# A change to a kernel

A Trainium2 kernel in raw Bass. Each change is traced through the code before it is run; then its result is given, and at the end why.

## The inputs

From the reference program:

~~~python
kernel_name = 'mk_decoder_postln_d1_seqx_r8_62f7e4'
~~~

The reference program's inputs, by name, type and shape:

~~~text
x: float32 [32, 128, 128]
ctx_1024: float32 [32, 128, 128]
mask_BxS2_ik1: int32 [32, 128]
L0_attn_ln1_g: float32 [128]
L0_attn_ln1_b: float32 [128]
L0_attn_ln2_g: float32 [128]
L0_attn_ln2_b: float32 [128]
L0_attn_ln3_g: float32 [128]
L0_attn_ln3_b: float32 [128]
L0_attn_w_pot: float32 [128, 2]
L0_attn_b_pot: float32 [2]
L0_attn_w_bk: float32 [2, 128]
L0_attn_b_bk: float32 [128]
L0_attn_w_qkv: float32 [128, 1536]
L0_attn_b_qkv: float32 [1536]
L0_attn_w_out: float32 [512, 128]
L0_attn_b_out: float32 [128]
L0_attn_w_ff1: float32 [128, 512]
L0_attn_b_ff1: float32 [512]
L0_attn_w_ff2: float32 [512, 128]
L0_attn_b_ff2: float32 [128]
L0_xattn_Wq: float32 [128, 128]
L0_xattn_bq: float32 [128]
L0_xattn_Wk: float32 [128, 128]
L0_xattn_bk: float32 [128]
L0_xattn_Wv: float32 [128, 128]
L0_xattn_bv: float32 [128]
L0_xattn_Wo: float32 [128, 128]
L0_xattn_bo: float32 [128]
L0_ffn_Wr: float32 [8, 128]
L0_ffn_W1: float32 [8, 512, 128]
L0_ffn_b1: float32 [8, 512]
L0_ffn_W2: float32 [8, 128, 512]
L0_ffn_b2: float32 [8, 128]
~~~

## The kernel

This version passes the check below. Parts that the changes do not touch are left out, as marked.

~~~python
from contextlib import ExitStack
import numpy as np
import concourse.bass as bass
from concourse import mybir
F32 = mybir.dt.float32
BF16 = mybir.dt.bfloat16
U32 = mybir.dt.uint32
F32R = mybir.dt.float32r
I32 = mybir.dt.int32
ALU = mybir.AluOpType
ACT = mybir.ActivationFunctionType
AX = mybir.AxisListType
P = 128
SEQS = 32
T = 4
G = SEQS // T
GT = T * P
HEADS, HD = 8, 64
PAIRS = HEADS // 2
XH, XD = 16, 8
XC = XH // 4
FF = 512
FC = FF // P
EXP = 8
# ... lines 25 to 30 stand in the diff
MASKED = -100.0
CL = 8
# ... lines 33 to 61 left out
def bass_decoder(nc, A):
    ctx = ExitStack()
    with ctx:
        def sb(name, shape, dt=F32):
            return ctx.enter_context(nc.sbuf_tensor(name, shape, dt))
        def sem(name):
            return ctx.enter_context(nc.semaphore(name))
# ... lines 69 to 73 left out
        after = sb("after", [P, P])
# ... lines 75 to 79 left out
        mask_i = sb("mask_i", [P, GT], I32)
        mask_b = sb("mask_b", [P, GT], BF16)
# ... lines 82 to 89 left out
        w_bk_bc = sb("w_bk_bc", [P, 2, P])
        b_bk_bc = sb("b_bk_bc", [P, P])
# ... lines 92 to 98 stand in the diff
        w_ff1 = sb("w_ff1", [P, FF])
        b_ff1, bg_ff1 = sb("b_ff1", [P, FC]), sb("bg_ff1", [P, FC])
# ... lines 101 to 110 left out
        w1_t = sb("w1_t", [P, EXP, FF + FC])
# ... lines 112 to 114 left out
        iota_t = sb("iota_t", [1, TILES])
        counts = sb("counts", [P, EXP])
# ... lines 117 to 125 stand in the diff
        n_tiles_i = sb("n_tiles_i", [P, EXP], I32)
        n_tiles = sb("n_tiles", [P, EXP])
# ... lines 128 to 130 left out
        tab_f = sb("tab_f", [1, 2, TILES])
        tab = sb("tab", [1, 2, TILES], I32)
# ... lines 133 to 135 left out
        vpad = sb("vpad", [P, T, XH, 32])
        negmax = [sb(f"negmax{n}", [P, 4, 32]) for n in range(2)]
# ... lines 138 to 144 stand in the diff
        zpot_row = sb("zpot_row", [2, SEQS * P])
        zpot_seq = sb("zpot_seq", [2 * SEQS, P])
# ... lines 147 to 158 left out
        S = sb("S", [2 * SEQS, CN + 1, 4])
# ... lines 160 to 169 left out
        frac = sb("frac", [2 * SEQS, 2, P])
        neg_id = sb("neg_id", [SEQS, SEQS])
# ... lines 172 to 177 stand in the diff
        xqT = sb("xqT", [P, GT])
        x1 = sb("x1", [P, T, P])
# ... lines 180 to 184 left out
        xnT = sb("xnT", [P, GT])
# ... lines 186 to 189 left out
        qT, kT = sb("qT", [P, PAIRS, GT]), sb("kT", [P, PAIRS, GT])
# ... lines 191 to 195 left out
        at = [mix[:, 1, n * GT * 2:(n + 1) * GT * 2].rearrange("p (r a n) -> p r a n", r=2, a=PAIRS)
              for n in range(2)]
        hebT = [sb(f"hebT{n}", [P, PAIRS, P]) for n in range(2)]
        hT = sb("hT", [P, FC, GT])
        ctxT = sb("ctxT", [P, GT])
        xa = sb("xa", [P, T, P])
        xab = sb("xab", [P, T, P])
        high, low = sb("high", [P, GT], F32R), sb("low", [P, GT], F32R)
        qr, kr = sb("qr", [P, XC, GT], F32R), sb("kr", [P, XC, GT], F32R)
        qm = [sb(f"qm{n}", [P, XC, P], F32R) for n in range(2)]
        cT = [sb(f"cT{n}", [P, XC, P]) for n in range(2)]
# ... lines 207 to 213 stand in the diff
        top_f = sb("top_f", [P, T, TOPK])
        onehot = sb("onehot", [P, T, TOPK, EXP], BF16)
# ... lines 216 to 220 left out
        picked = sb("picked", [P, T, TOPK, EXP])
        slot_f = sb("slot_f", [P, T, TOPK])
        slot_u = sb("slot_u", [P, T, TOPK], U32)
        xt = [xn[:, n, :] for n in range(UNROLL)]
        xtT = [xnT[:, n * P:(n + 1) * P] for n in range(2)]
        w1c = [qT[:, :, :].rearrange("p a n -> p (a n)")[:, n * (FF + FC):(n + 1) * (FF + FC)]
# ... lines 227 to 233 stand in the diff
            "p (t k n) -> p t k n", t=T, k=TOPK) for m in range(4)]
        acc = [x1, x1b, xbk, cumg]
# ... lines 236 to 239 left out
        out_tiles = [x2, xb]
# ... lines 241 to 250 left out
        pool_const = sem("pool_const")
# ... lines 252 to 272 left out
        xn_ready = sem("xn_ready")
# ... lines 274 to 276 left out
        negmax_ready = sem("negmax_ready")
        rsum_ready = sem("rsum_ready")
# ... lines 279 to 288 stand in the diff
        x_in = [sem(f"x_in{n}") for n in range(UNROLL)]
        home_in = [sem(f"home_in{n}") for n in range(2 * UNROLL)]
# ... lines 291 to 300 left out
        dve_held, pool_held, sp_held, act_held = (
            sem("dve_held"), sem("pool_held"), sem("sp_held"), sem("act_held"))
# ... lines 303 to 311 stand in the diff
        def take(pe, g, name):
# ... lines 313 to 315 left out
        def filled(eng, g, name):
            b = BANK[name]
            eng.wait_ge(full[b], nth(g, name) + 1)
            return bank[b]
        def drained(eng, g, name):
            eng.wait_ge(free[BANK[name]], nth(g, name) + 2)
        def settled(eng, g, name):
            b = BANK[name]
            eng.wait_ge(free[b], g * PER_GROUP[b] + (FIRST[b] + 1))
        def pad(eng, experts):
            for e in experts:
# ... lines 327 to 333 stand in the diff
        PRE_LOADS = [
            (w_pot[:, :], A["w_pot"]), (b_pot[:, :], A["b_pot"]),
            (ln1_g[:, :], A["ln1_g"]), (ln1_b[:, :], A["ln1_b"]), (ident[:, :], A["ident"]),
            (antid[:, :], A["antid"]), (fold_id[:, :], A["fold_id"]),
        ]
        LOADS = [
            (tri[:, :], A["tri"]), (after[:, :], A["after"]), (future[:, :], A["future"]),
            (pos_only[:, :], A["pos_only"]),
            (ln2_g[:, :], A["ln2_g"]), (ln2_b[:, :], A["ln2_b"]),
            (ln3_g[:, :], A["ln3_g"]), (ln3_b[:, :], A["ln3_b"]),
            (w_bk_bc[:, 0, :], A["w_bk"][0:1, :].broadcast_to([P, P])),
            (w_bk_bc[:, 1, :], A["w_bk"][1:2, :].broadcast_to([P, P])),
            (b_bk_bc[:, :], A["b_bk"].broadcast_to([P, P])),
            (w_qkv[:, :], A["w_qkv"]), (b_qk[:, :], A["b_qk"]), (b_v_row[:, :], A["b_v"]),
            (w_out[:, :, :], A["w_out"]), (b_out_bc[:, :], A["b_out"].broadcast_to([P, P])),
            (w_ff1[:, :], A["w_ff1"]), (b_ff1[:, :], A["b_ff1"]), (w_ff2[:, :, :], A["w_ff2"]),
            (b_ff2_bc[:, :], A["b_ff2"].broadcast_to([P, P])),
            (wq_t[:, :], A["wq_t"]), (wk_t[:, :], A["wk_t"]),
            (bq_col[:, :], A["bq"]), (bk_col[:, :], A["bk"]),
            (q_ones[:, :], A["q_ones"]), (k_ones[:, :], A["k_ones"]),
            (place[:, :, :], A["place"]),
# ... lines 355 to 362 stand in the diff
            (w1_t[:, :, :], A["w1_t"]), (w2_t[:, :, :, :], A["w2_t"]),
            (b2_bc[:, :, :], A["b2"].unsqueeze(0).broadcast_to([P, EXP, P])),
        ]
        @block.sync
        def _(sp):
            for dst, src in PRE_LOADS:
                sp.dma_start(dst, src).then_inc(pre_loaded, 16)
            for q in range(4):
                part = slice(q * 2 * GT, (q + 1) * 2 * GT)
                sp.dma_start(xT_all[:, part], A["xT"][:, part]).then_inc(xT_loaded[q], 16)
            for q in range(4):
                sp.dma_start(x_all[:, 8 * q:8 * q + 8, :],
# ... lines 375 to 382 stand in the diff
            sp.wait_ge(green_ready, 1)
            sp.dma_start(ctxT[:, :], A["ctxT"][:, 0:GT]).then_inc(ctx_loaded, 16)
            load_mask(0)
            with sp.Fori(0, G - 1) as g:
# ... lines 387 to 401 stand in the diff
            pad(sp, range(0, EXP, 2))
            sp.wait_ge(table_ready, 1)
            rows = [row_of(n) for n in range(UNROLL)]
            sp.wait_ge(padded, 16 * EXP)
            sp.wait_ge(scattered, 16 * SEQS * TOPK)
# ... lines 407 to 421 stand in the diff
                row = row_of(n)
                row_in(n, n, row)
                home_of(n, row, None)
            with sp.Fori(0, TILES // (2 * UNROLL) - 1) as i:
                for n in range(2 * UNROLL):
                    j = i * (2 * UNROLL) + (2 * UNROLL + n)
                    row = row_of(j)
                    row_in(j, n, row)
                    home_of(n, row, i * 32 + (16 + 16 * (n // UNROLL)))
            for n in range(UNROLL):
                sp.wait_ge(y_out[n], 16 * (TILES // UNROLL))
            both = ys[0:SEQS * P * TOPK, :].rearrange("(s p k) n -> p s (k n)", p=P, k=TOPK)
            def rows_back(g, n):
                sp.wait_ge(combined, g * T + T)
                sp.sem_inc(sp_held, 1)
                sp.dma_start(two_rows[n].rearrange("p t k n -> p t (k n)"), both[:, bass.ds(g * T, T), :]
                             ).then_inc(y_back[n], 16)
            def store(g, n):
                sp.wait_ge(outc_ready, g + 1 + 4)
                sp.sem_inc(sp_held, 1)
                sp.dma_start(A["out"][:, bass.ds(g * T, T), :], out_tiles[n][:, :, :]).then_inc(stored[n], 16)
# ... lines 443 to 453 left out
        def _(act):
            for n in range(G):
                act.wait_ge(zrow_mm, n + 1)
                nc.scalar.activation(zpot_row[:, n * GT:(n + 1) * GT], bank[n % 2][0:2, :],
                                     ACT.Copy).then_inc(zrow_copied, 1)
# ... lines 459 to 474 left out
            def drain(g, name, dst, func=ACT.Copy, bias=None, scale=1.0, src=None):
# ... lines 476 to 505 left out
            with act.Fori(0, G) as g:
# ... lines 507 to 523 left out
                for t in range(T):
                    for i in range(4):
                        drain(g, f"st{t}i{i}", pT[t % 2][:, i, :, :].rearrange("p c n -> p (c n)"), ACT.Exp)
                    drain(g, f"xpv{t}", cT[t % 2][:, :, :].rearrange("p c n -> p (c n)"))
                    if t < 2:
# ... lines 529 to 534 stand in the diff
            act.wait_ge(ends_ready, 1)
            pad(act, range(1, EXP, 2))
            act.sem_inc(gelu_done, 2)
            def gelu(j, n):
                act.wait_ge(h_mm, j + 1 + 2)
                act.wait_ge(y_mm, j + 1)
                for c in range(FC):
                    ins = nc.scalar.activation(hx[n][:, c, :], bank[2 + n][:, c * P:(c + 1) * P], ACT.Gelu,
                                               bias=w1c[n][:, FF + c:FF + c + 1])
                ins.then_inc(gelu_done, 1)
            in_turn = 6 * UNROLL
            with act.Fori(0, TILES // in_turn) as i:
                for n in range(in_turn):
                    gelu(i * in_turn + n, n % 2)
            def first_part(g, m, turns):
# ... lines 550 to 552 left out
                act.sem_inc(act_held, 1)
                for t in range(T):
                    ins = nc.scalar.activation(part[n][:, t, :], two_rows[m][:, t, 0, :], ACT.Copy,
                                               scale=gate_all[:, bass.ds(g * T + t, 1), 0])
# ... lines 557 to 576 left out
        def _(pool):
            nc.gpsimd.memset(ones[:, :], 1.0).then_inc(pool_const, 1)
            nc.gpsimd.memset(mean_w[:, :], 1.0 / P).then_inc(pool_const, 1)
            nc.gpsimd.memset(minus_half[:, :], -0.5).then_inc(pool_const, 1)
# ... lines 581 to 592 stand in the diff
            nc.gpsimd.memset(vpad[:, :, :, XD:XD + 1], 1.0).then_inc(pool_const, 1)
            pool.wait_ge(mv1_ready, 1)
# ... lines 595 to 605 left out
            nc.gpsimd.tensor_copy(place_r[:, :, :], place[:, :, :]).then_inc(folded, 1)
# ... lines 607 to 613 left out
            pool.sem_inc(pool_held, 1)
            nc.gpsimd.tensor_scalar(w_qkv[:, :], w_qkv[:, :], ln2_g[:, 0:1], None, ALU.mult).then_inc(folded, 1)
            nc.gpsimd.tensor_scalar(w_ff1[:, :], w_ff1[:, :], ln3_g[:, 0:1], None, ALU.mult).then_inc(folded, 1)
# ... lines 617 to 623 stand in the diff
                pool.sem_inc(pool_held, 1)
                nc.gpsimd.tensor_scalar(vare[:, t:t + 1], mv[:, t, 1:2], EPS, None, ALU.add
# ... lines 626 to 629 left out
            def first_sums(k):
                nc.gpsimd.tensor_tensor(
                    xbk[:, :, :], x_all[:, bass.ds(k * T, T), :],
                    b_bk_bc[:, :].unsqueeze(1).broadcast_to([P, T, P]), ALU.add).then_inc(xbk_ready, 1)
                nc.gpsimd.tensor_tensor(
                    cumg[:, :, :], gamma[:, bass.ds(k * T, T)].unsqueeze(2).broadcast_to([P, T, P]),
                    tri[:, :].unsqueeze(1).broadcast_to([P, T, P]), ALU.mult).then_inc(cumg_ready, 1)
            def masks(k):
                pool.wait_ge(mask_loaded, k * 16 + 16)
                pool.sem_inc(pool_held, 1)
                nc.gpsimd.tensor_copy(mask_b[:, :], mask_i[:, :]).then_inc(maskb_ready, 1)
            def residuals(k):
                nc.gpsimd.tensor_tensor(
                    x1b[:, :, :], x1[:, :, :],
                    b_out_bc[:, :].unsqueeze(1).broadcast_to([P, T, P]), ALU.add).then_inc(x1b_ready, 1)
                nc.gpsimd.tensor_tensor(
                    xf[:, :, :], x_all[:, bass.ds(k * T, T), :],
                    b_ff2_bc[:, :].unsqueeze(1).broadcast_to([P, T, P]), ALU.add).then_inc(xf_ready, 1)
            first_sums(0)
            masks(0)
# ... lines 650 to 661 stand in the diff
                first_sums(g + 1)
                pool.wait_ge(xf_ready, g + 1)
# ... lines 664 to 668 left out
                    ln_scale(g, LNA, t)
                pool.wait_ge(xn_ready, ln_nth(g, LNA, T - 1) + 1)
# ... lines 671 to 677 stand in the diff
                for t in range(T):
                    ln_scale(g, LNB, t)
# ... lines 680 to 704 stand in the diff
                    results_out(i * (2 * UNROLL) + n, n, i * 16 + 16)
            def first_sum(g, m):
# ... lines 707 to 709 left out
                pool.sem_inc(pool_held, 1)
                nc.gpsimd.tensor_tensor(acc[m][:, :, :], part[n][:, :, :], x_all[:, bass.ds(g * T, T), :],
                                        ALU.add).then_inc(sum0_ready, 1)
            def last_scale(g, m):
                pool.wait_ge(mvc_ready, g * T + T)
                pool.sem_inc(pool_held, 1)
# ... lines 716 to 724 left out
                pool.sem_inc(pool_held, 1)
                nc.gpsimd.tensor_scalar(shiftc[m][:, :], shiftc[m][:, :], -1.0, None, ALU.mult
                                        ).then_inc(rstdc_ready, 1)
            pool.sem_inc(sum0_ready, 2)
            pool.sem_inc(outc_ready, 4)
# ... lines 730 to 738 left out
        @block.vector
        def _(dve):
# ... lines 741 to 747 stand in the diff
                                    ).then_inc(lnb_ready, 1)
            dve.wait_ge(wmean_mm, 1)
# ... lines 750 to 764 left out
            nc.vector.tensor_tensor(
                zpot[:, :, :], bank[4][:, 0:2 * SEQS].rearrange("p (a s) -> p a s", a=2),
                rstd1[:, :].unsqueeze(1).broadcast_to([P, 2, SEQS]), ALU.mult).then_inc(zlink, 1)
# ... lines 768 to 791 left out
            rows = 2 * SEQS
            link(nc.vector.tensor_copy(d_row[:, :, :].rearrange("p a n -> p (a n)"), bank[5][0:rows, 0:2 * P]))
# ... lines 794 to 797 left out
            for j in range(CL):
                y1 = Y[:, j + 1, :, :, :]
                side(nc.vector.tensor_tensor(
                    Ya[:, :, :, :].rearrange("p a b c -> p (a b) c"), y1.rearrange("p a b c -> p (a b) c"),
                    dre[:, :, j].unsqueeze(1).broadcast_to([rows, 4, CN]), ALU.mult))
                link(nc.vector.tensor_tensor(
                    Yb[:, :, :, :], y1[:, :, ::-1, :],
                    dim[:, :, :, j].unsqueeze(1).broadcast_to([rows, 2, 2, CN]), ALU.mult))
# ... lines 806 to 817 left out
            link(nc.vector.tensor_tensor(Cs[:, :, :], Cf, crec[:, :].unsqueeze(2).broadcast_to([rows, CN, 16]),
                                         ALU.mult))
            for c in range(CN - 1):
                link(nc.vector.tensor_tensor(
                    Sp[:, :, :], Cs[:, c, :].rearrange("p (o n) -> p o n", o=4),
                    S[:, c, :].unsqueeze(1).broadcast_to([rows, 4, 4]), ALU.mult))
# ... lines 824 to 830 left out
            for Sx, Zx, Px in ((Sa, Z, Pr), (Sb, Zb, Pi)):
                link(nc.vector.tensor_tensor(
                    Zx[:, :, :, :].rearrange("p j n c -> p j (n c)"), Yf,
                    Sx[:, :, :, :].rearrange("p a b c -> p (a b c)").unsqueeze(1).broadcast_to(
                        [rows, CL + 1, 4 * CN]), ALU.mult))
# ... lines 836 to 875 left out
            def ln_stats(g, stage, t, src):
                dve.wait_ge(sum_ready, ln_nth(g, stage, t) + 1)
                nc.vector.bn_stats(stats[:, t, :], src).then_inc(bn_ready, 1)
            def ln_moments(g, stage, t):
                dve.wait_ge(bn_ready, ln_nth(g, stage, t) + 1)
                dve.sem_inc(dve_held, 1)
                nc.vector.bn_aggr(mv[:, t, :], stats[:, t, :]).then_inc(mv_ready, 1)
            def ln_apply(g, stage, t, src, dst):
                dve.wait_ge(rstd_ready, ln_nth(g, stage, t) + 1)
                nc.vector.tensor_scalar(dst, src, mv[:, t, 0:1], rstd[:, t:t + 1], ALU.subtract,
                                        ALU.mult).then_inc(xn_ready, 1)
# ... lines 887 to 937 left out
            dve.sem_inc(xb_free, 1)
# ... lines 939 to 946 left out
            with dve.Fori(0, G) as g:
                def heb_sum(t):
# ... lines 949 to 954 left out
                    dve.sem_inc(sum_ready, 1)
# ... lines 956 to 971 left out
                def residual_stats(stage, name, t, src):
                    drained(dve, g, name)
                    dve.sem_inc(sum_ready, 1)
# ... lines 975 to 982 left out
                def maxima(t):
# ... lines 984 to 991 left out
                    nc.vector.tensor_tensor(
                        qm[t % 2][:, :, :], b[:, 0:P].unsqueeze(1).broadcast_to([P, XC, P]),
                        qr[:, :, t * P:(t + 1) * P].bitcast(F32), ALU.add).then_inc(free[BANK[f"mT{t}"]], 1)
                def normalise(t):
# ... lines 996 to 999 left out
                    nc.vector.tensor_tensor(
                        cx[:, t, :, :], heads[:, :, 0:XD],
                        rsum[:, t, :].unsqueeze(2).broadcast_to([P, XH, XD]), ALU.mult
# ... lines 1003 to 1016 left out
                for t in range(T + 2):
                    if t < T:
                        residual(f"xo{t}", x2[:, t, :], xab[:, t, :])
                    if 0 <= t - 1 < T:
                        residual_stats(LNB, f"xo{t - 1}", t - 1, x2[:, t - 1, :])
# ... lines 1022 to 1027 stand in the diff
                decayed(g, 0)
                b = filled(dve, g, "rl")
# ... lines 1030 to 1032 left out
                dve.sem_inc(dve_held, 1)
# ... lines 1034 to 1037 left out
                dve.sem_inc(dve_held, 1)
# ... lines 1039 to 1044 left out
                nc.vector.tensor_copy(top_f[:, :, :], top_i[:, :, 0:TOPK]).then_inc(route_link, 1)
                dve.wait_ge(route_link, g * 6 + 3)
                nc.vector.tensor_tensor(
                    onehot[:, :, :, :].rearrange("p t k e -> p (t k) e"),
                    iota_e[:, :].unsqueeze(1).broadcast_to([P, T * TOPK, EXP]),
                    top_f[:, :, :].rearrange("p t k -> p (t k)").unsqueeze(2).broadcast_to(
                        [P, T * TOPK, EXP]), ALU.is_equal).then_inc(route_link, 1)
# ... lines 1052 to 1058 left out
                nc.vector.reciprocal(gate_all[:, bass.ds(g * T, T), 0], wsum[:, :])
                nc.vector.reciprocal(wrec[:, :], wsum[:, :]).then_inc(route_link, 1)
                dve.wait_ge(route_link, g * 6 + 6)
                nc.vector.tensor_tensor(gate_all[:, bass.ds(g * T, T), 1], ratio[:, :], wrec[:, :], ALU.mult)
                keys_low(g, g + 1)
                b = filled(dve, g, "rank")
                nc.vector.tensor_tensor(
                    places[:, :, :], b[:, 0:T * EXP].rearrange("p (t e) -> p t e", t=T),
                    counts[:, :].unsqueeze(1).broadcast_to([P, T, EXP]), ALU.add).then_inc(places_ready, 1)
# ... lines 1068 to 1070 left out
                for k in range(TOPK):
                    ins = nc.vector.tensor_tensor(picked[:, :, k, :], onehot[:, :, k, :], places[:, :, :],
                                                  ALU.mult)
                ins.then_inc(places_ready, 1)
                dve.wait_ge(places_ready, g * 3 + 2)
# ... lines 1076 to 1082 stand in the diff
                tl[0] += 1
                ins.then_inc(table_link, 1)
# ... lines 1085 to 1092 left out
            tlink(nc.vector.tensor_scalar(step_rows[:, :], n_tiles[:, :], -float(P), float(REGION), ALU.mult,
# ... lines 1094 to 1098 left out
            tlink(nc.vector.tensor_tensor(
                begun, iota_t[:, :].unsqueeze(1).broadcast_to([1, EXP - 1, TILES]),
                starts[:, 1:EXP].unsqueeze(2).broadcast_to([1, EXP - 1, TILES]), ALU.is_ge))
            tlink(nc.vector.tensor_tensor(
                begun_w, begun,
                step_rows[0:1, 0:EXP - 1].unsqueeze(2).broadcast_to([1, EXP - 1, TILES]), ALU.mult))
# ... lines 1105 to 1111 left out
            dve.sem_inc(turned_copied, 2)
            dve.sem_inc(y_added, 2)
            dve.sem_inc(combined, 4 * T)
            for n in range(2):
                dve.sem_inc(stored[n], 1)
# ... lines 1117 to 1120 left out
            def weights(j, n):
                e = dve.value_load(tab[0:1, 0, bass.ds(j, 1)], min_val=0, max_val=EXP - 1)
                dve.wait_ge(gelu_done, j + 1)
                nc.vector.tensor_copy(w1c[n], w1_t[:, bass.ds(e, 1), :].rearrange("p a n -> p (a n)")
                                      ).then_inc(w1_in, 1)
            def results(j, i, n):
                e = dve.value_load(tab[0:1, 0, bass.ds(j, 1)], min_val=0, max_val=EXP - 1)
# ... lines 1128 to 1130 left out
                nc.vector.tensor_tensor(ysb[n], bank[4 + n % 2][:, 0:P],
                                        b2_bc[:, bass.ds(e, 1), :].rearrange("p a n -> p (a n)"), ALU.add
# ... lines 1133 to 1143 left out
            with dve.Fori(0, TILES // UNROLL - 2) as i:
# ... lines 1145 to 1148 left out
            for n in range(UNROLL):
                j = TILES - UNROLL + n
                if j + 2 < TILES:
                    turned_rows(j + 2, n % 2)
                    weights(j + 2, n % 2)
                results(j, TILES // UNROLL - 2, n)
            def combine(g, m):
                n = m % 2
                dve.wait_ge(sum0_ready, g + 1 + 2)
                for t in range(T):
                    nc.vector.scalar_tensor_tensor(
                        out=acc[m][:, t, :], in0=two_rows[m][:, t, 1, :],
                        scalar=gate_all[:, bass.ds(g * T + t, 1), 1],
# ... lines 1162 to 1165 left out
                for t in range(T):
                    dve.wait_ge(bnc_ready, g * T + t + 1)
                    dve.sem_inc(dve_held, 1)
# ... lines 1169 to 1171 left out
                    combine(i * 4 + m, m)
        @block.tensor
# ... lines 1174 to 1180 stand in the diff
            mm(bank[3][:, 0:2], lnb_cols[:, 0, :], w_pot[:, :], start=True, stop=False)
            mm(bank[3][:, 0:2], ones[0:1, :], b_pot[:, :], start=False, stop=True).then_inc(potbias_mm, 1)
            pe.wait_ge(wpotc_ready, 1)
            for n in range(G):
# ... lines 1185 to 1188 left out
                mm(bank[n % 2][0:2, :], w_potc[:, :], xT_all[:, n * GT:(n + 1) * GT], start=True,
# ... lines 1190 to 1204 left out
            mm(bank[2][:, :], lnb_cols[:, 1, :], w_qkv[:, 2 * FF:3 * FF], start=True, stop=False)
            mm(bank[2][:, :], ones[0:1, :], b_v_row[:, :], start=False, stop=True).then_inc(bias_mm, 1)
# ... lines 1207 to 1219 left out
            for b in range(NB):
                pe.sem_inc(free[b], 1)
# ... lines 1222 to 1225 left out
            def spin(b, n, first=0):
                for _ in range(n):
                    mm(b[:, tile(first).start:], ident_b[:, :],
                       future_b[:, :].unsqueeze(1).broadcast_to([P, T - first, P]), start=True, stop=True)
            def turn(g, name, stage, src, spins=(0, 0, 0, 0)):
                b = take(pe, g, name)
                for t in range(T):
                    spin(b, spins[t], t)
                    pe.wait_ge(xn_ready, ln_nth(g, stage, t) + 1)
# ... lines 1235 to 1257 left out
            def keys(g, p):
                wide(g, f"k{p}", w_qkv[:, FF + p * P:FF + (p + 1) * P], xqT[:, :])
            def values(g, t):
                wide(g, f"v{t}", xqT[:, tile(t)], w_qkv[:, 2 * FF:3 * FF])
# ... lines 1262 to 1266 left out
            def scores(g, t):
# ... lines 1268 to 1270 left out
                for p in range(PAIRS):
                    for r in range(2):
                        rows = slice(HD * r, HD * r + HD)
                        ins = mm(halves[r][:, tile(p)], kT[rows, p, tile(t)], qT[rows, p, tile(t)],
# ... lines 1275 to 1312 left out
            with pe.Fori(0, G) as g:
# ... lines 1314 to 1364 left out
                def max_scores(t):
# ... lines 1366 to 1373 left out
                    for c in range(XC):
                        for i in range(4):
                            rows = slice(32 * i, 32 * i + 32)
# ... lines 1377 to 1387 left out
                def key_scores(t):
                    drained(pe, g, f"mT{t}")
                    b = [take(pe, g, f"st{t}i{i}") for i in range(4)]
                    for c in range(XC):
                        for i in range(4):
                            rows = slice(32 * i, 32 * i + 32)
# ... lines 1394 to 1454 left out
                for t in range(T - 1):
                    later = T - 1 - t
                    mm(b[:, (t + 1) * EXP:T * EXP], ones_b[:, :],
                       chosen[:, t, :].unsqueeze(1).broadcast_to([P, later, EXP]), start=False, stop=True,
                       skip_group_check=True)
                for t in range(T):
                    ins = mm(b[:, T * EXP:T * EXP + EXP], ones_b[:, :], chosen[:, t, :], start=(t == 0),
# ... lines 1462 to 1468 left out
            pe.sem_inc(turned, UNROLL)
            pe.sem_inc(h_mm, 2)
            pe.sem_inc(y_mm, 2)
            def turn_rows(j, i, n):
                pe.wait_ge(x_in[n], i * 16 + 16)
                pe.wait_ge(turned_copied, j + 1)
                nc.tensor.transpose(bank[n % 2][:, 0:P], xt[n], ident[:, :]).then_inc(turned, 1)
# ... lines 1476 to 1483 left out
            def outputs(j, n):
                e = pe.value_load(tab[0:1, 0, bass.ds(j, 1)], min_val=0, max_val=EXP - 1)
                pe.wait_ge(gelu_done, j + 1 + 2)
                pe.wait_ge(y_added, j + 1)
                for c in range(FC):
                    ins = mm(bank[4 + n % 2][:, 0:P], hx[n % 2][:, c, :],
                             w2_t[:, bass.ds(e, 1), c, :].rearrange("p a n -> p (a n)"), start=(c == 0),
# ... lines 1491 to 1495 left out
            with pe.Fori(0, TILES // UNROLL - 1) as i:
# ... lines 1497 to 1501 left out
            for n in range(UNROLL):
                j = TILES - UNROLL + n
                if j + 2 < TILES:
                    turn_rows(j + 2, (j + 2) // UNROLL, (j + 2) % UNROLL)
                if j + 1 < TILES:
                    hidden(j + 1, n + 1)
                outputs(j, n)
def host_layout(inp):
    f = {k: np.asarray(v) for k, v in inp.items()}
    i128 = np.arange(P)
    c = np.ascontiguousarray
    head, d = np.divmod(np.arange(32), XD)
    place = np.zeros((XC, 32, 4, 4, 32), np.float32)
    for which, copies in enumerate(((0, 1), (2,), (0, 2), (1,))):
        for n in copies:
            place[:, np.arange(32), which, head, n * XD + d] = 1.0
    row_one = np.zeros((4, 32, XC), np.float32)
    row_one[:, 24, :] = 1.0
    k_one = np.zeros((4, 32, XC), np.float32)
    for n in range(XC):
        k_one[:, 28 + n, n] = 1.0
    pos = np.zeros((P, 4, 32), np.float32)
    pos[:, :, 24] = MASKED
    b = f["L0_attn_b_qkv"]
    return {
        "x": c(f["x"].transpose(1, 0, 2)), "xT": c(f["x"].reshape(SEQS * P, P).T),
        "ctxT": c(f["ctx_1024"].reshape(SEQS * P, P).T), "mask": c(f["mask_BxS2_ik1"].reshape(1, -1)),
        "w_pot": f["L0_attn_w_pot"], "b_pot": f["L0_attn_b_pot"].reshape(1, 2),
        "ln1_g": f["L0_attn_ln1_g"].reshape(P, 1), "ln1_b": f["L0_attn_ln1_b"].reshape(P, 1),
        "ln2_g": f["L0_attn_ln2_g"].reshape(P, 1), "ln2_b": f["L0_attn_ln2_b"].reshape(P, 1),
        "ln3_g": f["L0_attn_ln3_g"].reshape(P, 1), "ln3_b": f["L0_attn_ln3_b"].reshape(P, 1),
        "ident": np.eye(P, dtype=np.float32), "antid": c(np.eye(P, dtype=np.float32)[::-1]),
        "tri": (i128[:, None] <= i128[None, :]).astype(np.float32),
        "after": (i128[:, None] > i128[None, :]).astype(np.float32),
        "future": (i128[None, :] < i128[:, None]).astype(np.float32) * np.float32(FAR),
        "pos_only": pos.reshape(P, P), "place": place.reshape(P, 4, P),
        "fold_id": c(np.tile(np.eye(SEQS, dtype=np.float32), (2, 1))),
        "w_bk": f["L0_attn_w_bk"], "b_bk": f["L0_attn_b_bk"].reshape(1, P),
        "w_qkv": f["L0_attn_w_qkv"], "b_qk": c(b[:2 * FF].reshape(2 * PAIRS, P).T),
        "b_v": c(b[2 * FF:].reshape(1, FF)),
        "w_out": c(f["L0_attn_w_out"].reshape(PAIRS, P, P).transpose(1, 0, 2)),
        "b_out": f["L0_attn_b_out"].reshape(1, P),
        "w_ff1": f["L0_attn_w_ff1"], "b_ff1": c(f["L0_attn_b_ff1"].reshape(FC, P).T),
        "w_ff2": c(f["L0_attn_w_ff2"].reshape(FC, P, P).transpose(1, 0, 2)),
        "b_ff2": f["L0_attn_b_ff2"].reshape(1, P),
        "wq_t": c(f["L0_xattn_Wq"].T), "wk_t": c(f["L0_xattn_Wk"].T),
        "bq": f["L0_xattn_bq"].reshape(P, 1), "bk": f["L0_xattn_bk"].reshape(P, 1),
        "q_ones": row_one.reshape(P, XC), "k_ones": k_one.reshape(P, XC),
        "wv_t": c(f["L0_xattn_Wv"].T), "wo_t": c(f["L0_xattn_Wo"].T),
        "bv": f["L0_xattn_bv"].reshape(P, 1), "bo": f["L0_xattn_bo"].reshape(1, P),
        "wr_t": c(f["L0_ffn_Wr"].T),
        "w1_t": c(np.concatenate([f["L0_ffn_W1"].transpose(2, 0, 1),
                                  f["L0_ffn_b1"].reshape(EXP, FC, P).transpose(2, 0, 1)], axis=2)),
        "w2_t": c(f["L0_ffn_W2"].reshape(EXP, P, FC, P).transpose(3, 0, 2, 1)),
# ... lines 1556 to 1563 stand in the diff
def kernel(**inputs):
    import concourse.bacc as bacc
    from concourse.bass_utils import run_bass_kernel_spmd
    arrays = {"in_" + k: np.ascontiguousarray(v) for k, v in host_layout(inputs).items()}
    nc = bacc.Bacc("TRN2", target_bir_lowering=False, num_devices=1)
    A = {k[3:]: nc.dram_tensor(k, v.shape, mybir.dt.from_np(v.dtype), kind="ExternalInput").ap()
         for k, v in arrays.items()}
    A["out"] = nc.dram_tensor("out", (P, SEQS, P), F32, kind="ExternalOutput").ap()
    bass_decoder(nc, A)
    r = run_bass_kernel_spmd(nc, [arrays], core_ids=[0])
    return np.ascontiguousarray(r.results[0]["out"].transpose(1, 0, 2))
~~~

## The check

Each version is built for the chip and then run in the instruction-level simulator with its race detector on. The run must end, and the outputs must be finite and agree with the reference within bounds. A version can fail by a data race, a semaphore race, a deadlock, NaN or inf, wrong values, a read of memory that it has not written, or a refusal by the build. The simulator fills memory that was never written with NaN and refuses most reads of bytes that still belong to an earlier tile.

## Change 1, to the kernel above

~~~diff
--- before.py
+++ after.py
@@ -25,6 +25,7 @@
 TOPK = 2
 TILES = SEQS * TOPK + EXP
 UNROLL = 4
+RW = P + 4
 REGION = (SEQS + TILES - SEQS * TOPK + 1) * P
 ETA, DT, GAMMA_FLOOR, EPS = 0.1, 0.01, 0.1, 1e-5
 XSCALE = XD ** -0.5
@@ -92,7 +93,6 @@
         w_qkv = sb("w_qkv", [P, 3 * HEADS * HD])
         b_qk = sb("b_qk", [P, 2 * PAIRS])
         bg_qk = sb("bg_qk", [P, 2 * PAIRS])
-        b_v_row = sb("b_v_row", [1, FF])
         bg_v = sb("bg_v", [P, FF])
         w_out = sb("w_out", [P, PAIRS, P])
         b_out_bc = sb("b_out_bc", [P, P])
@@ -117,9 +117,9 @@
         slot_base = sb("slot_base", [P, EXP])
         tri_b = sb("tri_b", [P, P], BF16)
         ones_b = sb("ones_b", [P, P], BF16)
-        zeros = sb("zeros", [P, P])
+        pad_rows = sb("pad_rows", [P, RW])
+        xb_rows = [sb(f"xb_rows{k}", [P, T, RW]) for k in range(TOPK)]
         home_all = sb("home_all", [P, SEQS, TOPK], U32)
-        home_now = sb("home_now", [P, T, TOPK], U32)
         gate_all = sb("gate_all", [P, SEQS, TOPK])
         n_rows = sb("n_rows", [P, EXP])
         n_rows_i = sb("n_rows_i", [P, EXP], I32)
@@ -138,7 +138,6 @@
         group_ctx, ctx = ctx, ctx.enter_context(ExitStack())
         xT_all = sb("xT_all", [P, SEQS * P])
         future = sb("future", [P, P])
-        place = sb("place", [P, 4, P])
         st1 = sb("st1", [P, SEQS, 6])
         mv1 = sb("mv1", [P, SEQS, 2])
         rstd1 = sb("rstd1", [P, SEQS])
@@ -172,6 +171,7 @@
         fold_id = sb("fold_id", [2 * SEQS, SEQS])
         den = sb("den", [P, 2, SEQS])
         ga, gb = sb("ga", [P, SEQS]), sb("gb", [P, SEQS])
+        place, b_v_row = sb("place", [P, 4, P]), sb("b_v_row", [1, FF])
         ctx.close()
         ctx = group_ctx
         xbk = sb("xbk", [P, T, P])
@@ -207,7 +207,7 @@
         rsum = sb("rsum", [P, T, XH])
         cx = sb("cx", [P, T, XH, XD])
         cxT = sb("cxT", [P, GT])
-        xb = sb("xb", [P, T, P])
+        xb = xb_rows[0][:, :, 0:P]
         top8 = sb("top8", [P, T, 8])
         lg = sb("lg", [P, T, EXP])
         top_i = sb("top_i", [P, T, 8], U32)
@@ -227,7 +227,7 @@
                for n in range(2)]
         hx = [hT[:, :, n * P:(n + 1) * P] for n in range(2)]
         ysb = [xa[:, n, :] for n in range(UNROLL)]
-        home = sb("home", [P, 2 * UNROLL], U32)
+        home = sb("home", [P, 2 * UNROLL, RW - P])
         begun, begun_w = (kT[0:1, n, 0:(EXP - 1) * TILES].rearrange("p (e j) -> p e j", e=EXP - 1)
                           for n in range(2))
         two_rows = [mix[:, m // 2, m % 2 * 2 * GT:(m % 2 + 1) * 2 * GT].rearrange(
@@ -279,10 +279,7 @@
         below_ready, ratio_ready, route_link = sem("below_ready"), sem("ratio_ready"), sem("route_link")
         places_ready = sem("places_ready")
         chosen_ready, slot_ready = sem("chosen_ready"), sem("slot_ready")
-        xkept = sem("xkept")
-        home_free = sem("home_free")
-        spare_filled, home_copied, home_scattered = (
-            sem("spare_filled"), sem("home_copied"), sem("home_scattered"))
+        xkept, xb_copied = sem("xkept"), sem("xb_copied")
         scattered, xb_free = sem("scattered"), sem("xb_free")
         table_link, table_ready = sem("table_link"), sem("table_ready")
         padded, ends_ready = sem("padded"), sem("ends_ready")
@@ -303,9 +300,8 @@
         part_ready, sum0_ready = sem("part_ready"), sem("sum0_ready")
         LN3, LN2, LNA, LNB = range(4)
         NLN = 4 * T
-        xs = nc.dram_tensor("expert_in", (EXP * REGION, P), F32, kind="Internal").ap()
-        homes = nc.dram_tensor("expert_home", (EXP * REGION + GT * TOPK, 1), U32, kind="Internal").ap()
-        ys = nc.dram_tensor("expert_out", (SEQS * P * TOPK + EXP * REGION, P), F32, kind="Internal").ap()
+        xs = nc.dram_tensor("expert_in", (EXP * REGION, RW), F32, kind="Internal").ap()
+        ys = nc.dram_tensor("expert_out", (SEQS * P * TOPK + P, P), F32, kind="Internal").ap()
         def nth(g, name):
             b = BANK[name]
             return NTH_FIRST[name] if g is None else g * PER_GROUP[b] + (FIRST[b] + NTH[name])
@@ -327,7 +323,7 @@
                 n_pad = 1 if e < EXP - 1 else TILES - SEQS * TOPK + 1
                 end = eng.value_load(ends_i[0:1, e:e + 1], min_val=e * REGION, max_val=e * REGION + SEQS * P)
                 eng.dma_start(xs[bass.ds(end, n_pad * P), :].rearrange("(a p) n -> p a n", p=P),
-                              zeros[:, :].unsqueeze(1).broadcast_to([P, n_pad, P])).then_inc(padded, 16)
+                              pad_rows[:, :].unsqueeze(1).broadcast_to([P, n_pad, RW])).then_inc(padded, 16)
         def ln_nth(g, stage, t):
             return t if g is None else g * NLN + (T + stage * T + t)
         block = ctx.enter_context(nc.Block())
@@ -355,8 +351,7 @@
             (wv_t[:, :], A["wv_t"]), (wo_t[:, :], A["wo_t"]), (bv_col[:, :], A["bv"]),
             (bo_row[:, :], A["bo"]), (wr_t[:, :], A["wr_t"]),
             (iota_e[:, :], A["iota_e"].broadcast_to([P, EXP])), (iota_t[:, :], A["iota_t"]),
-            (home_all[:, :, :], A["home"]), (home_now[:, :, :], A["home"][:, 0:T, :]),
-            (slot_u[:, :, :], A["no_slot"]),
+            (home_all[:, :, :], A["home"]), (pad_rows[:, :].bitcast(U32), A["pad_rows"]),
             (slot_base[:, :], A["slot_base"].broadcast_to([P, EXP])),
         ]
         EXPERT_LOADS = [
@@ -375,8 +370,6 @@
                              A["x"][:, 8 * q:8 * q + 8, :]).then_inc(x_loaded[q], 16)
             for dst, src in LOADS:
                 sp.dma_start(dst, src).then_inc(weights_loaded, 16)
-            sp.dma_start(homes[0:EXP * REGION, :].rearrange("(p n) a -> p (n a)", p=P), A["spare"].rearrange("(p n) a -> p (n a)", p=P)
-                         ).then_inc(spare_filled, 16)
             def load_mask(at):
                 sp.dma_start(mask_i[0:P:32, :], A["mask"][:, bass.ds(at, GT)].broadcast_to([4, GT])
                              ).then_inc(mask_loaded, 16)
@@ -387,15 +380,11 @@
                 filled(sp, g, "cv")
                 sp.dma_start(ctxT[:, :], A["ctxT"][:, bass.ds(g * GT + GT, GT)]).then_inc(ctx_loaded, 16)
                 load_mask(g * GT + GT)
-                sp.wait_ge(home_scattered, g * (16 * T * TOPK) + 16 * T * TOPK)
-                sp.sem_inc(home_free, 1)
                 sp.wait_ge(scattered, g * (16 * T * TOPK) + 16 * T * TOPK)
                 sp.sem_inc(xb_free, 1)
             filled(sp, G - 1, "cv")
             sp.dma_start(ctxT[:, :], A["ctxT"][:, 0:GT]).then_inc(ctx_loaded, 16)
             load_mask(0)
-            sp.wait_ge(home_scattered, 16 * SEQS * TOPK)
-            sp.sem_inc(home_free, 1)
             def row_of(j):
                 return sp.value_load(tab[0:1, 1, bass.ds(j, 1)], min_val=0, max_val=EXP * REGION - P)
             sp.wait_ge(ends_ready, 1)
@@ -407,15 +396,14 @@
             def row_in(j, n, row):
                 sp.wait_ge(turned, j + 1)
                 sp.sem_inc(sp_held, 1)
-                sp.dma_start(xt[n % UNROLL], xs[bass.ds(row, P), :]).then_inc(x_in[n % UNROLL], 16)
+                sp.dma_start(xt[n % UNROLL], xs[bass.ds(row, P), 0:P]).then_inc(x_in[n % UNROLL], 16)
             def home_of(n, row, pace):
                 if pace is not None:
                     sp.wait_ge(y_out[n % UNROLL], pace)
                     sp.sem_inc(sp_held, 1)
-                sp.dma_start(home[:, n:n + 1], homes[bass.ds(row, P), :]).then_inc(home_in[n], 16)
+                sp.dma_start(home[:, n, :], xs[bass.ds(row, P), P:RW]).then_inc(home_in[n], 16)
             for n in range(UNROLL):
                 row_in(n, n, rows[n])
-            sp.wait_ge(home_scattered, 16 * (SEQS + T) * TOPK)
             for n in range(UNROLL):
                 home_of(n, rows[n], None)
             for n in range(UNROLL, 2 * UNROLL):
@@ -529,6 +517,8 @@
                         queries(g, 2 + t)
                 drain(g, "cxT", cxT[:, :])
                 drain(g, "xbT", xnT[:, :])
+                act.wait_ge(xn_ready, ln_nth(g, LNB, T - 1) + 1)
+                nc.scalar.activation(xb_rows[1][:, :, 0:P], xb[:, :, :], ACT.Copy).then_inc(xb_copied, 1)
                 act.wait_ge(below_ready, g + 1)
                 nc.scalar.activation(ratio[:, :], below[:, :], ACT.Exp).then_inc(ratio_ready, 1)
                 keys_high(g, g + 1)
@@ -581,12 +571,13 @@
             nc.gpsimd.memset(Y[:, 0:2, :, :, :], 0.0).then_inc(pool_const, 1)
             nc.gpsimd.memset(S[:, 0, :], 0.0).then_inc(pool_const, 1)
             nc.gpsimd.memset(vpad[:, :, :, :], 0.0).then_inc(pool_const, 1)
-            nc.gpsimd.memset(zeros[:, :], 0.0).then_inc(pool_const, 1)
             nc.gpsimd.memset(ones_b[:, :], 1.0).then_inc(pool_const, 1)
+            for k in range(TOPK):
+                nc.gpsimd.memset(xb_rows[k][:, :, P:RW], 0.0).then_inc(pool_const, 1)
             for n in range(2):
                 nc.gpsimd.memset(negmax[n][:, :, :], 0.0).then_inc(pool_const, 1)
             nc.gpsimd.memset(mask_i[:, :], 0).then_inc(pool_const, 1)
-            pool.wait_ge(pool_const, 11)
+            pool.wait_ge(pool_const, 12)
             nc.gpsimd.memset(Y[:, 0, 0, 0, :], 1.0).then_inc(pool_const, 1)
             nc.gpsimd.memset(Y[:, 1, 1, 0, :], 1.0).then_inc(pool_const, 1)
             nc.gpsimd.memset(S[:, 0, 2:3], 1.0).then_inc(pool_const, 1)
@@ -617,7 +608,6 @@
             pool.wait_ge(green_ready, 1)
             for q in range(4):
                 pool.wait_ge(x_loaded[q], 16)
-            pool.wait_ge(spare_filled, 16)
             def ln_scale(g, stage, t):
                 n = ln_nth(g, stage, t)
                 pool.wait_ge(mv_ready, n + 1)
@@ -650,12 +640,6 @@
             for t in range(T):
                 ln_scale(None, LN2, t)
             residuals(0)
-            def homes_out():
-                for t in range(T):
-                    for k in range(TOPK):
-                        nc.gpsimd.indirect_dma_start(
-                            homes[:, :], bass.IndirectOffsetOnAxis(ap=slot_u[:, t, k:k + 1], axis=0),
-                            home_now[:, t, k:k + 1], None).then_inc(home_scattered, 16)
             with pool.Fori(0, G) as g:
                 for t in range(T):
                     ln_scale(g, LN3, t)
@@ -671,7 +655,6 @@
                 nc.gpsimd.tensor_tensor(
                     xab[:, :, :], xa[:, :, :],
                     bo_bc[:, :].unsqueeze(1).broadcast_to([P, T, P]), ALU.add).then_inc(xab_ready, 1)
-                homes_out()
                 filled(pool, g, "cv")
                 masks(g + 1)
                 residuals(g + 1)
@@ -680,25 +663,22 @@
                 pool.wait_ge(xn_ready, ln_nth(g, LNB, T - 1) + 1)
                 pool.sem_inc(pool_held, 1)
                 nc.gpsimd.tensor_copy(x_all[:, bass.ds(g * T, T), :], xb[:, :, :]).then_inc(xkept, 1)
-                pool.wait_ge(home_free, g + 1)
+                pool.wait_ge(slot_ready, g + 1)
+                pool.wait_ge(xb_copied, g + 1)
                 pool.sem_inc(pool_held, 1)
-                nc.gpsimd.tensor_copy(home_now[:, :, :], home_all[:, bass.ds(g * T, T), :]
-                                      ).then_inc(home_copied, 1)
-                pool.wait_ge(slot_ready, g + 1)
-                pool.wait_ge(home_copied, g + 1)
-                pool.sem_inc(pool_held, 1)
-                for t in range(T):
-                    for k in range(TOPK):
-                        nc.gpsimd.indirect_dma_start(
-                            xs[:, :], bass.IndirectOffsetOnAxis(ap=slot_u[:, t, k:k + 1], axis=0),
-                            xb[:, t, :], None).then_inc(scattered, 16)
-            homes_out()
+                for t in range(T):
+                    nc.gpsimd.indirect_dma_start(
+                        xs[:, :], bass.IndirectOffsetOnAxis(ap=slot_u[:, t, 0:1], axis=0),
+                        xb_rows[0][:, t, :], None).then_inc(scattered, 16)
+                    nc.gpsimd.indirect_dma_start(
+                        xs[:, :], bass.IndirectOffsetOnAxis(ap=slot_u[:, t, 1:2], axis=0),
+                        xb_rows[1][:, t, :], None).then_inc(scattered, 16)
             def results_out(j, n, first):
                 pool.wait_ge(y_added, j + 1 + 2)
                 pool.wait_ge(home_in[n], first)
                 pool.sem_inc(pool_held, 1)
                 nc.gpsimd.indirect_dma_start(
-                    ys[:, :], bass.IndirectOffsetOnAxis(ap=home[:, n:n + 1], axis=0),
+                    ys[:, :], bass.IndirectOffsetOnAxis(ap=home[:, n, 0:1].bitcast(U32), axis=0),
                     ysb[n % UNROLL], None).then_inc(y_out[n % UNROLL], 16)
             with pool.Fori(0, TILES // (2 * UNROLL)) as i:
                 for n in range(2 * UNROLL):
@@ -741,7 +721,7 @@
             nc.vector.memset(gamma[:, SEQS:], 0.0).then_inc(scan_link, 1)
             nc.vector.memset(green[:, :, SEQS:], 0.0).then_inc(scan_link, 1)
             dve.wait_ge(pre_loaded, 16 * len(PRE_LOADS))
-            dve.wait_ge(pool_const, 15)
+            dve.wait_ge(pool_const, 16)
             nc.vector.tensor_scalar(w_potg[:, :], w_pot[:, :], ln1_g[:, 0:1], None, ALU.mult
                                     ).then_inc(wpotg_ready, 1)
             nc.vector.tensor_scalar(lnb_cols[:, 0, :], ones[:, :], ln1_b[:, 0:1], None, ALU.mult
@@ -1022,6 +1002,9 @@
                     if 0 <= t - 2 < T:
                         ln_moments(g, LNB, t - 2)
                 dve.wait_ge(xb_free, g + 1)
+                for k in range(TOPK):
+                    nc.vector.tensor_copy(xb_rows[k][:, :, P:P + 1].bitcast(U32),
+                                          home_all[:, bass.ds(g * T, T), k:k + 1])
                 for t in range(T):
                     ln_apply(g, LNB, t, x2[:, t, :], xb[:, t, :])
                 values(g, 3)
@@ -1076,7 +1059,7 @@
                 nc.vector.tensor_reduce(slot_f[:, :, :], picked[:, :, :, :], AX.X, ALU.add
                                         ).then_inc(places_ready, 1)
                 dve.wait_ge(places_ready, g * 3 + 3)
-                dve.wait_ge(home_free, g + 1)
+                dve.wait_ge(xb_free, g + 1)
                 nc.vector.tensor_copy(slot_u[:, :, :], slot_f[:, :, :]).then_inc(slot_ready, 1)
             tl = [0]
             def tlink(ins):
@@ -1174,7 +1157,7 @@
         def _(pe):
             mm = nc.tensor.matmul
             pe.wait_ge(pre_loaded, 16 * len(PRE_LOADS))
-            pe.wait_ge(pool_const, 15)
+            pe.wait_ge(pool_const, 16)
             pe.wait_ge(wpotg_ready, 1)
             mm(bank[2][:, 0:2], mean_w[:, :], w_potg[:, :], start=True, stop=True).then_inc(wmean_mm, 1)
             pe.wait_ge(lnb_ready, 1)
@@ -1556,8 +1539,9 @@
         "b2": f["L0_ffn_b2"],
         "iota_e": np.arange(EXP, dtype=np.float32).reshape(1, EXP),
         "home": c(np.arange(SEQS * P * TOPK, dtype=np.uint32).reshape(SEQS, P, TOPK).transpose(1, 0, 2)),
-        "no_slot": c(np.arange(P * T * TOPK, dtype=np.uint32).reshape(P, T, TOPK) + EXP * REGION),
-        "spare": (np.arange(EXP * REGION, dtype=np.uint32) + SEQS * P * TOPK).reshape(EXP * REGION, 1),
+        "pad_rows": c(np.concatenate([np.zeros((P, P), np.uint32),
+                                      (np.arange(P, dtype=np.uint32) + SEQS * P * TOPK)[:, None],
+                                      np.zeros((P, RW - P - 1), np.uint32)], axis=1)),
         "iota_t": np.arange(TILES, dtype=np.float32).reshape(1, TILES),
         "slot_base": (np.arange(EXP, dtype=np.float32) * REGION - 1).reshape(1, EXP),
     }
~~~

### Trace

1. The hunks, in order.
- `RW = P + 4` = 132.
- `b_v_row` leaves the long-lived scope.
- `zeros` becomes `pad_rows` [P,132]; `xb_rows[0..1]` [P,4,132] added; `home_now` removed.
- `place` leaves the head of the short-lived scope.
- `place` and `b_v_row` are declared just before `ctx.close()`.
- `xb` becomes a view of `xb_rows[0][:, :, 0:P]`.
- `home` becomes F32 [P,8,4].
- Semaphores `home_free`, `spare_filled`, `home_copied`, `home_scattered` go; `xb_copied` comes.
- `xs` rows widen to 132; `homes` goes; `ys` shrinks to 8192+128 rows.
- `pad` sends `pad_rows`.
- LOADS: `home_now` and `slot_u` loads replaced by `pad_rows`.
- Sync: spare fill and home waits removed; `row_in` and `home_of` read columns of `xs`.
- ACT: copy `xb` into `xb_rows[1]`, increments `xb_copied`.
- Pool: two memsets replace one; `pool_const` 11 becomes 12; `homes_out` removed; scatters send 132-wide rows; `results_out` indexes `home[:, n, 0:1]`.
- DVE and PE: `pool_const` 15 becomes 16; DVE copies home indices into column P; the `slot_u` write waits on `xb_free`.
- Host: `pad_rows` replaces `no_slot` and `spare`.

2. Does `pool_const` count right? Before the Pool wait: ones, mean_w, minus_half, Y, S, vpad = 6, ones_b = 7, two `xb_rows` memsets = 9, two negmax = 11, mask_i = 12. The old list had `zeros` in place of the two, giving 11, which matches the old constant. Four memsets follow: 16. All three waits agree.

3. Do the moved tiles collide with group tiles? `b_v_row` is read once in the PE prologue, in `mm(bank[2][:, :], ones[0:1, :], b_v_row[:, :], ...).then_inc(bias_mm, 1)`. `place` is read by Pool into `place_r`. Both now sit at the end of the closed scope, whose bytes `xbk`, `x1`, `qT` and the rest reuse. `place` was in this scope already; `b_v_row` is new to it. Which group tile overlays them, and the waits that chain that tile's first write to `bias_mm`, are in lines left out. A second question is whether the LOADS DMAs into these addresses race anything: they are issued before `green_ready` and target bytes owned by no other tile of that scope. The point stays open on the overlay only.

4. Space. Added to the long-lived scope: `xb_rows` 2×4×132×4 = 4224 B, `pad_rows` +16 B; removed `b_v_row` 2048 B and `home_now` 32 B. Group scope: `xb` −2048 B, `home` +96 B. Short scope: +2048 B. The group path nets about +200 B, the short path about +4.2 KiB. The total cannot be formed from the printed lines.

5. Who writes every byte of `xb_rows[k][:, t, :]` before the scatter? Columns 128..131: Pool memset, covered for DVE by `pool_const` 16. Column 128: the DVE copy each group. Columns 0..127 of row 0: `ln_apply`; of row 1: the ACT copy. No column is unwritten.

6. Is the DVE home copy ordered before the scatter? It carries no increment. It precedes the `ln_apply` calls and the `slot_u` copy on the same queue, and Pool waits `slot_ready >= g+1`. The Trainium skill, PSUM page, states that the VectorE queue is strict FIFO; between the copy and the `slot_u` write stand several DVE self-waits (`route_link`, `places_ready`) on later instructions. The Trainium skill, VectorE page, warns of same-engine read-after-write; no DVE instruction reads column 128, so that hazard does not arise. Values reach 8191, exact in fp32 arithmetic, and the output is a U32 view. Shapes are [P,4,1] on both sides.

7. Write-after-read on `xb_rows` against the scatter of the previous group. `dve.sem_inc(xb_free, 1)` primes the count to 1. g=0: DVE waits ≥1, met. g=1: waits ≥2; Sync increments after `scattered >= 128`, all 8 scatters of group 0. g=7: waits ≥8, Sync's seventh trip (g=6) after `scattered >= 896`. The wait at 128·(g+1) cannot be filled by group g+1's scatters, since those need `slot_ready` g+2, which follows `xb_free` g+2. Home copy and `ln_apply` sit behind this wait.

8. The ACT copy. It waits `xn_ready >= ln_nth(g, LNB, 3)+1` = 16g+20: 20, then 36, last 132, the same count Pool uses for `xb`. Its write to `xb_rows[1]` follows DVE's `xb_free` wait through that count, so the previous scatter is finished. Its read of `xb` precedes the next `ln_apply` through `xb_copied` → scatter → `scattered` → `xb_free`. Its columns 0..127 are disjoint from DVE's column 128. Deadlock: DVE's LNB applies need Pool's `ln_scale`, not anything later on ACT; ACT's `ratio` follows the copy, and Pool waits for `xb_copied` only before the scatters. No cycle forms.

9. `slot_u` lost its load. First write is the DVE copy; first read is the scatter after `slot_ready`, as the early `homes_out` is gone. The overwrite in group g waits `xb_free >= g+1`, meaning the scatters that read the old indices are complete.

10. Removed blocks and their waits. `spare_filled`, `home_scattered`, `home_free`, `home_copied` lose every printed producer and waiter together. `home_of` relied on `home_scattered`; it now reads `xs`, and Sync has passed `padded >= 128` and `scattered >= 1024` before the first `row_in`. LOADS shrinks by one entry; the `weights_loaded` waits are left out. The orderings of `pad_rows` and `home_all` reads after their loads pass through those waits; `home_all` moves its reader from Pool to DVE.

11. Are all rows read from `xs` written? Each tile holds scattered rows or pad rows, both now written 132 wide, so columns 128..131 are defined wherever columns 0..127 were. The strided reads `xs[..., 0:P]` and `xs[..., P:RW]` have contiguous last dims of 512 B and 16 B. Indices travel as F32 subnormal bit patterns through same-dtype DMAs, which copy bytes; they are finite.

12. Do pad rows make two writes collide in `ys`? Pad row p carries index 8192+p, at most 8319, inside 8320 rows. Within one tile the partition sets differ: a tile starting at offset r into the pad has distinct p per row, so indices are unique in one DMA. Across tiles they are not. Before the change `spare` gave each `xs` row its own `ys` row. Now every expert's last partial tile holds pad rows 0..k, and so writes `ys` rows 8192..8192+k. The trailing tiles after the last expert are all pad: 72 tiles minus the used ones, where used is at most 64+8 and typically near 68, so several consecutive tiles each write all 128 spare rows.

13. Are those writes ordered? `results_out(j)` waits on `y_added` and `home_in[n]`. `home_of` for tile j waits `y_out[n % 4]` at 16 or 32 plus 32i, the completion of the scatter 8 tiles back: tile 8 (i=0, n=0) waits for 16, tile 0's scatter. The DVE `results` guard on `ysb[n]`, left out, is indexed by slot, four tiles back. Nothing printed makes scatter j+1 wait for `y_out` of scatter j. The Trainium skill, DMA page, states that two DMAs on the same queue are not ordered and that only the completion semaphore orders them. Tiles 70 and 71, both pad, write the same DRAM bytes unordered.

14. Weighing. Counts, coverage and cycles close in steps 2 and 5 to 11. The overlay of `b_v_row` and the space total remain possible faults on unseen lines. The spare rows of `ys` are never read (`both` stops at 8192), so values stay right, but the write-after-write between neighbouring pad tiles occurs whenever two trailing tiles are padding, and no printed wait orders it. The forecast is a data race on `ys`, provided the detector resolves indirect destinations by row.

Verdict before the run: it fails with a data race (chance of passing: 42 in 100).

### Result

The version failed with a data race.

~~~text
RaceCondition: Single-core race (core 0)
WRITE(expert_out) without proper synchronization with prior op WRITE(expert_out) that updates y_out3 to 272, but this WRITE only waited on y_out3 >= 256. Both are SDMA packets (numbered per (queue, engine) ring, over the whole run, in the order their producers registered them): prior is packet #131 on SWDGE queue 0 (qPoolDynamic) engine 0; current is packet #132 on SWDGE queue 0 (qPoolDynamic) engine 0: same ring (engine 0), but no packet from #131 up to (not including) #132 carries DMB or WB, and a bit on the later packet itself orders nothing before it. Remedy: DMB or WB on the earlier packe [cut]
Prior Instruction I-1566 :  PL DMACopy out=[dt.float32@expert_out_set:[[128, 8320], [1, 128]]] in=[dt.float32@xa_set+384:[[512, 128], [1, 128]], dt.uint32@home_set+12:[[32, 128], [1, 1]], R[Pool_last_index_1564]] queue=qPoolDynamic mode=Copy oob_is_err=True cce_op=AluOpType.bypass single_packet=False ant_dge_precooked=False  update:S[y_out3]+=16
Current Instruction I-1574 :  PL DMACopy out=[dt.float32@expert_out_set:[[128, 8320], [1, 128]]] in=[dt.float32@xa_set:[[512, 128], [1, 128]], dt.uint32@home_set+16:[[32, 128], [1, 1]], R[Pool_last_index_1572]] queue=qPoolDynamic mode=Copy oob_is_err=True cce_op=AluOpType.bypass single_packet=False ant_dge_precooked=False  update:S[y_out0]+=16
~~~

## Trying a fix

Step 13 found it: `y_out3` to 272 belongs to prior scatter 67 (`home_set+12`), the current one is scatter 68 (`home_set+16`), and y_out3 >= 256 covers only scatter 63. Distinct spare rows per pad copy, not another wait, remove the shared bytes for every expert.

~~~diff
--- before.py
+++ after.py
@@ -118,5 +118,4 @@
         tri_b = sb("tri_b", [P, P], BF16)
         ones_b = sb("ones_b", [P, P], BF16)
-        pad_rows = sb("pad_rows", [P, RW])
         xb_rows = [sb(f"xb_rows{k}", [P, T, RW]) for k in range(TOPK)]
         home_all = sb("home_all", [P, SEQS, TOPK], U32)
@@ -302,5 +301,6 @@
         NLN = 4 * T
         xs = nc.dram_tensor("expert_in", (EXP * REGION, RW), F32, kind="Internal").ap()
-        ys = nc.dram_tensor("expert_out", (SEQS * P * TOPK + P, P), F32, kind="Internal").ap()
+        ys = nc.dram_tensor("expert_out", (SEQS * P * TOPK + (EXP + TILES - SEQS * TOPK) * P, P), F32,
+                            kind="Internal").ap()
         def nth(g, name):
             b = BANK[name]
@@ -324,5 +324,6 @@
                 end = eng.value_load(ends_i[0:1, e:e + 1], min_val=e * REGION, max_val=e * REGION + SEQS * P)
                 eng.dma_start(xs[bass.ds(end, n_pad * P), :].rearrange("(a p) n -> p a n", p=P),
-                              pad_rows[:, :].unsqueeze(1).broadcast_to([P, n_pad, RW])).then_inc(padded, 16)
+                              A["pad_rows"][e * P:(e + n_pad) * P, :].rearrange("(a p) n -> p a n", p=P)
+                              ).then_inc(padded, 16)
         def ln_nth(g, stage, t):
             return t if g is None else g * NLN + (T + stage * T + t)
@@ -352,5 +353,5 @@
             (bo_row[:, :], A["bo"]), (wr_t[:, :], A["wr_t"]),
             (iota_e[:, :], A["iota_e"].broadcast_to([P, EXP])), (iota_t[:, :], A["iota_t"]),
-            (home_all[:, :, :], A["home"]), (pad_rows[:, :].bitcast(U32), A["pad_rows"]),
+            (home_all[:, :, :], A["home"]),
             (slot_base[:, :], A["slot_base"].broadcast_to([P, EXP])),
         ]
@@ -1540,7 +1541,8 @@
         "iota_e": np.arange(EXP, dtype=np.float32).reshape(1, EXP),
         "home": c(np.arange(SEQS * P * TOPK, dtype=np.uint32).reshape(SEQS, P, TOPK).transpose(1, 0, 2)),
-        "pad_rows": c(np.concatenate([np.zeros((P, P), np.uint32),
-                                      (np.arange(P, dtype=np.uint32) + SEQS * P * TOPK)[:, None],
-                                      np.zeros((P, RW - P - 1), np.uint32)], axis=1)),
+        "pad_rows": c(np.concatenate([
+            np.zeros(((EXP + TILES - SEQS * TOPK) * P, P), np.uint32),
+            (np.arange((EXP + TILES - SEQS * TOPK) * P, dtype=np.uint32) + SEQS * P * TOPK)[:, None],
+            np.zeros(((EXP + TILES - SEQS * TOPK) * P, RW - P - 1), np.uint32)], axis=1)).view(np.float32),
         "iota_t": np.arange(TILES, dtype=np.float32).reshape(1, TILES),
         "slot_base": (np.arange(EXP, dtype=np.float32) * REGION - 1).reshape(1, EXP),
~~~

Experts 0 to 6 take one pad block each and expert 7 takes nine, 16 blocks in all, so 2048 pad rows carry distinct indices inside the enlarged `ys`. No two scatters then share a row. SBUF use falls by 528 bytes per partition. The risks are the DRAM-to-DRAM pad with a register offset, the `weights_loaded` waits on left-out lines, likely taken from the list length, and a second fault in the later combine. These seem small. Chance of passing: 87 in 100.

The patched version passed the check.

The run confirms the cure: unique pad rows end the race, and the `weights_loaded` waits hold with the shorter `LOADS`. It was not run on a chip. "covers only scatter 63" is false: y_out3 >= 256 counts slot 3's sixteen scatters, 63 being the last. "No two scatters then share a row" also rests on the left-out tile table. The patch gives up the SBUF pad source and the 8320-row `ys`, now 10240 rows.

## Why change 1 failed

The rule that step 13 cites decides the case: the writes of two DMAs on one queue are not ordered by the queue, and a wait on the earlier one's full completion count orders them. Before the change no such wait was needed between neighbouring tiles, because `spare` gave each `xs` row its own `ys` row.

`both` reads only rows below 8192, so on the printed code a chip's output would be unharmed (not run).

The trace in hindsight. Steps 12 and 13 decided it and hold. One figure in step 4 is off: the short path grows by 4224 + 16 − 2048 − 32 + 2048 = 4208 B, which is 4.1 KiB, not 4.2 KiB. "Typically near 68" and "Tiles 70 and 71, both pad" were guesses about routing; the reported pair is tiles 67 and 68. The four-back DVE guard in step 13, the overlay of `b_v_row` in step 3, the space total in step 4 and the `weights_loaded` waits in step 10 rested on left-out lines. The build accepted the space. The patched version leaves the moved `b_v_row`, the moved `place` and the DVE home copy as the change made them, and it passed. Step 14's proviso holds: earlier scatters with the same printed destination pattern went unreported, so rows are likely resolved.

To carry over. When a change makes the padding or dummy rows of an indirect scatter share destination indices, check uniqueness across all DMAs that can be in flight together, not only within one. Giving each row its own destination cures it, and so does a wait for the earlier DMA's full completion count before the later one.
